# Adaptive layer norm, Mamba selective scan and top-two mixture-of-experts MLP

A Trainium2 kernel in raw Bass, and a series of changes to it. Each change is traced through the code, then its result is given.

The kernel is written with explicit semaphores, and each engine runs its own instruction stream. In the scan phase eight chunks of 16 states pass through a pipeline: the scalar engine forms decays in PSUM, the vector engine drives and scans, GPSIMD weighs each state by C, and the tensor engine sums the products in `pair(6)`, which is banks 6 and 7 of `PS`. `leave` multiplies each finished sum by the gate `szT`, stores it in `uT` and counts it in `yev_done`. After that `outward_y` projects `uT` tile by tile, the vector engine adds the residual and normalises, and `logits` starts the routing in banks 6 and 7. Rows are then scattered to per-expert regions in DRAM, and the experts run over slots with double-buffered tiles.

## The inputs

The reference program's inputs, by name, type and shape:

~~~text
L0_attn_hidden_states: float32 [2, 1024, 256]
L0_attn_Wx: float32 [128, 256]
L0_attn_bx: float32 [128]
L0_attn_Wz: float32 [512, 256]
L0_attn_bz: float32 [512]
L0_attn_conv_w: float32 [512, 1, 4]
L0_attn_conv_b: float32 [512]
L0_attn_WB: float32 [128, 256]
L0_attn_WC: float32 [512, 256]
L0_attn_Wdt_down: float32 [128, 256]
L0_attn_Wdt: float32 [512, 128]
L0_attn_bdt: float32 [512]
L0_attn_A_log: float32 [512, 16]
L0_attn_D: float32 [512]
L0_attn_Wout: float32 [256, 512]
L0_attn_bout: float32 [256]
L0_ffn_gate_kernel: float32 [256, 8]
L0_ffn_w0_kernel: float32 [8, 256, 512]
L0_ffn_w1_kernel: float32 [8, 256, 512]
L0_ffn_wo_kernel: float32 [8, 512, 256]
L0_c: float32 [2, 256]
L0_wmod: float32 [256, 1536]
~~~

## The kernel

This version passes the check below. Parts that the changes do not touch are left out, as marked.

~~~python
import itertools
from contextlib import ExitStack
import numpy as np
import concourse.bass as bass
from concourse import mybir
F32 = mybir.dt.float32
BF16 = mybir.dt.bfloat16
U32 = mybir.dt.uint32
I32 = mybir.dt.int32
ALU = mybir.AluOpType
ACT = mybir.ActivationFunctionType
AX = mybir.AxisListType
P = 128
NB = 2
L = 1024
DM = 256
DIN = 512
DXB = 128
DS = 16
DC = 4
NE = 8
MLP = 512
T = NB * L
NT = T // P
NTB = L // P
KD = DM // P
CH = DIN // P
HF = 512
BLK = P // DS
NG = NB * CH
GS = NG * DS
HC = P // DS
HB = P // (DIN // DXB) // DS
PARTS = 3
KM = MLP // P
LAG = 4
RC = 4
HR = 4
PR = 2
SHARED = (2, 6, 10, 14)
OWN = DS - len(SHARED)
NS = (2 * T - NE) // P + NE
EPS = 1e-5
XW = DM + 5
BX, CB, BDT, DD, BZ, CW, AL = 0, CH, 2 * CH, 3 * CH, 4 * CH, 5 * CH, 5 * CH + CH * DC
NCOL = AL + DIN // BLK
CI8, CIS, CYW, CTRI = P, P + NE, P + NE + NS, P + NE + NS + 2 * P - BLK
SPAIRS = (NS - 3) // 2
RT = T + P
XR = NE * RT + 8 * P
NQ = 4
TQ = NT // NQ
NX = NS - NE
assert NS % 2 and NS - T * 2 // P <= 8
def adaln_mamba_moe(nc, x, cols, rows, consts, sels, cT, wmod, wx, wz, wB, wC, wdd, wdt, wout, gate, w0, w1, wo, out):
    ctx = ExitStack()
    with ctx:
        def sb(name, shape, dt=F32):
            return ctx.enter_context(nc.sbuf_tensor(name, shape, dt))
        def sem(name):
            return ctx.enter_context(nc.semaphore(name))
        xs_dram = nc.dram_tensor("expert_in_scratch", (XR, XW), F32, kind="Internal").ap()
        rows_dram = nc.dram_tensor("mod_rows_scratch", (NB, 4 * DM), F32, kind="Internal").ap()
        B_dram = nc.dram_tensor("B_parts_scratch", (NG, PARTS, 32, L), BF16, kind="Internal").ap()
        A_dram = nc.dram_tensor("A_scratch", (DIN, DS), F32, kind="Internal").ap()
        C_dram = nc.dram_tensor("C_scratch", (NB * DIN, L), F32, kind="Internal").ap()
        du_dram = nc.dram_tensor("du_scratch", (NG, P, L), F32, kind="Internal").ap()
        PS = ctx.enter_context(nc.psum_tensor("PS", [P, 8, HF], F32))
# ... lines 69 to 106 left out
        Y = sb("Y", [P, NB * CH * L])
        POOL = 2 * NE * KD * MLP + NT * XW
        pool = sb("pool", [P, POOL])
        def carve(area, size):
            at = [0]
            def take(n, dt=F32):
                words = n if dt is not BF16 else n // 2
                a = area[:, at[0]:at[0] + words]
                at[0] += words
                assert at[0] <= size, at[0]
                return a if dt is F32 else a.bitcast(dt)
            return take
# ... lines 119 to 214 left out
        B_hi, B_rest, B_mid, B_lo = (sem(n) for n in ("B_hi", "B_rest", "B_mid", "B_lo"))
        B_out, C_out = sem("B_out"), [sem("C_out0"), sem("C_out1")]
        c_over, passed = sem("c_over"), sem("passed")
        sel_done, stk_free = sem("sel_done"), sem("stk_free")
        stk_in, crep_in = [sem("stk_in0"), sem("stk_in1")], [sem(f"crep_in{h}") for h in range(RC)]
        brep_mm, exp_done, dbu_done, ud_done = sem("brep_mm"), sem("exp_done"), sem("dbu_done"), sem("ud_done")
        spread_in, shared_done = sem("spread_in"), sem("shared_done")
        scan_done, prod_done, ysum_done, yev_done = sem("scan_done"), sem("prod_done"), sem("ysum_done"), sem("yev_done")
        d_done, zero_rows, xs_zeroed, z_mm, sz_done = (sem(n) for n in ("d_done", "zero_rows", "xs_zeroed", "z_mm", "sz_done"))
        folded, bout_done = (sem(n) for n in ("folded", "bout_done"))
        regated = sem("regated")
        o_mm, x2_step, stat2_done, aggr2_done, rstd2_done, centred = (
            sem(n) for n in ("o_mm", "x2_step", "stat2_done", "aggr2_done", "rstd2_done", "centred"))
        h2_rows, h2_mm, h2_done, g_mm = (sem(n) for n in ("h2_rows", "h2_mm", "h2_done", "g_mm"))
        route_step, gap_done, ex_done, max_done, index_done, picked, rank_mm, rank_read, count_mm = (
            sem(n) for n in ("route_step", "gap_done", "ex_done", "max_done", "index_done", "picked", "rank_mm", "rank_read", "count_mm"))
        w01_in, wo_in, sent, xg_in = sem("w01_in"), sem("wo_in"), [sem(f"sent{q}") for q in range(NQ)], [sem("xg_in0"), sem("xg_in1")]
        xT_mm, xT_done, h0_mm, h01_mm, sil_done, inter_done = (sem(n) for n in ("xT_mm", "xT_done", "h0_mm", "h01_mm", "sil_done", "inter_done"))
        iT_mm, iT_done, oe_mm, yo_done = (sem(n) for n in ("iT_mm", "iT_done", "oe_mm", "yo_done"))
# ... lines 234 to 238 left out
        def o_bank(t):
            return (4, 5)[t] if t < 2 else (t - 2) % 4
        def by_place(rows):
            return rows.rearrange("(h b) n -> b h n", h=HC)
        def owned_to(k):
            return k - shared_to(k)
        def shared_to(k):
            return sum(j < k for j in SHARED)
        def pair(bank):
            return PS[:, bank:bank + 2, :].rearrange("p a n -> p (a n)")
        x_dram = x.rearrange("(t p) n -> p t n", p=P)
# ... lines 250 to 252 left out
        def _(sp):
            wmod_rows = wmod.rearrange("(k p) n -> p k n", p=P)
            def x_rows(q):
                sp.dma_start(x_tok[:, 4 * q:4 * q + 4, :], x_dram[:, 4 * q:4 * q + 4, :]).then_inc(x_in[q], 16)
# ... lines 257 to 285 left out
            sp.dma_start(grow[:, :, :, :].rearrange("p b i n -> p (b i n)"),
                         rows_dram.rearrange("b n -> (b n)").unsqueeze(0).broadcast_to([P, NB * 4 * DM])).then_inc(grow_in, 16)
            def C_to_dram(b, c):
                sp.wait_ge(C_copied, b * CH + c + 2)
                sp.dma_start(C_dram[b * DIN + c * P:b * DIN + c * P + P, :], C_st[:, c % 2, :]).then_inc(C_out[c % 2], 16)
            def taps_of(c):
                for k in range(DC):
                    sp.dma_start(taps[P // DC * k:P // DC * (k + 1), c % 2, :],
                                 x_pad[P // CH * c:P // CH * (c + 1), k:k + L]).then_inc(taps_in[c % 2], 16)
            def du_to_dram(g):
                sp.wait_ge(du_made, g + 1)
                sp.dma_start(du_dram[g], du_st[g % 2]).then_inc(du_out[g % 2], 16)
# ... lines 298 to 313 left out
            def B_of(g2, r):
                sp.dma_start(stk[0:PARTS * 32, r, :],
                             B_dram[bass.ds(g2 * 2 + r, 1)].rearrange("g a i n -> (g a i) n")).then_inc(stk_in[r], 16)
            def du_of(g2, r):
                sp.dma_start(du[:, r, :], du_dram[bass.ds(g2 * 2 + r, 1)].rearrange("g p n -> (g p) n")).then_inc(du_in[r], 16)
            sp.wait_ge(z_mm, 1)
            sp.wait_ge(B_out, 16 * CH * (1 + NB))
# ... lines 321 to 329 left out
            def emptied(n):
                first = n * RT if n < NE else NE * RT + (n - NE) * P
                sp.dma_start(xs_dram[first:first + P, :], zrow[:, :]).then_inc(xs_zeroed, 16)
            sp.sem_inc(prod_done, RC)
            def w0_of(e):
                sp.wait_ge(exp_done, DS * (e + 1))
                sp.dma_start(w0_sb[:, e], w0[e].rearrange("(k p) n -> p k n", p=P)).then_inc(w01_in, 16)
            def C_of(g2, last):
                for r in range(2):
                    for k in range(DS):
                        sp.wait_ge(prod_done, g2 * (2 * DS) + (r * DS + k + 1))
                        if r == 0 and k == RC // NB:
                            sp.wait_ge(z_mm, NB * CH)
                        sp.dma_start(crep[k % RC],
                                     C_dram.rearrange("(h s) n -> h s n", s=DS)[bass.ds((g2 * 2 + r) * HC, HC), k, :]
                                     .unsqueeze(0).broadcast_to([DS, HC, L])).then_inc(crep_in[k % RC], 16)
                        if last and k % 2:
                            emptied(r * NE + k // 2)
                        if last and k in (3, 7, 11):
                            w0_of(3 * r + k // 4)
                        if k == DS // 2 and not (last and r == 1):
                            sp.wait_ge(stk_free, g2 * 2 + (r + 1))
                            B_of(g2 + r, 1 - r)
                        if k == DS // 2 + 2 and not (last and r == 1):
                            sp.wait_ge(scan_done, g2 * (2 * DS) + (r * DS + 2))
                            du_of(g2 + r, 1 - r)
            for o in du_out:
                sp.wait_ge(o, 16 * (NG // 2))
            sp.wait_ge(z_mm, CH)
            with sp.Fori(0, NG // 2 - 1) as g2:
                C_of(g2, False)
            C_of(NG // 2 - 1, True)
            sp.wait_ge(ysum_done, RC + NG * DS)
            w0_of(NG - 2)
            w0_of(NG - 1)
            for e in range(NE):
                sp.dma_start(w1_sb[:, e], w1[e].rearrange("(k p) n -> p k n", p=P)).then_inc(w01_in, 16)
            sp.wait_ge(yev_done, 1 + NG)
            for e in range(NE):
                sp.dma_start(wo_sb[:, e], wo[e].rearrange("(k p) n -> p k n", p=P)).then_inc(wo_in, 16)
            for q in range(NQ):
                tiles = slice(TQ * q, TQ * q + TQ)
                sp.wait_ge(x2_step, TQ * q + TQ)
                sp.dma_start(out_dram[:, tiles, :], x_tok[:, tiles, :]).then_inc(x2_out, 16)
            def rows_in(first, r):
                sp.dma_start(xg[:, r, :], xs_dram[bass.ds(first, P), :]).then_inc(xg_in[r], 16)
            sp.wait_ge(o_mm, NT)
            sp.wait_ge(ready_known, 1)
# ... lines 378 to 390 left out
            def row_of(slot):
                return sp.value_load(rtab[0:1, bass.ds(slot, 1)], min_val=0, max_val=XR - P)
            with sp.Fori(NE // 2 - 1, SPAIRS) as s2:
                for r in range(2):
                    first = row_of(s2 * 2 + (r + 2))
# ... lines 396 to 403 left out
        def _(pe):
# ... lines 405 to 442 left out
                def project(bank, k_chunks, w, rhs, done):
                    for half in range(2):
                        for k in range(k_chunks):
                            m = pe.matmul(PS[:, bank + half, :], w(k), rhs(k, half), start=k == 0, stop=k == k_chunks - 1)
                    m.then_inc(done, 1)
                def h_cols(k, half):
                    return hT[:, k, bass.ds(b * L + half * HF, HF)]
                def x_of():
                    pe.wait_ge(h_done, NB * 4)
                    pe.wait_ge(u_done, b * CH + 2)
                    project(2, KD, lambda k: wx_sb[:, k, :], h_cols, x_mm)
                def conv(c):
                    pe.wait_ge(taps_in[c % 2], b * (64 * CH // 2) + (16 + 64 * (c // 2 + 1)))
                    pe.wait_ge(u_done, b * CH + (c + 1))
                    if c == 1:
                        pe.wait_ge(xpad_done, b + 1)
                    project(2 * (c % 2), 1, lambda k: w_conv[:, c, :],
                            lambda k, half: taps[:, c % 2, HF * half:HF * half + HF], conv_mm)
                def dd_of():
                    pe.wait_ge(dt_free, b * CH + 1)
                    project(4, KD, lambda k: wdd_sb[:, k, :], h_cols, six_mm)
                def B_of():
                    pe.wait_ge(C_copied, b * CH + 1)
                    project(6, KD, lambda k: wB_sb[:, k, :], h_cols, six_mm)
                def dt_of(c):
                    pe.wait_ge(dt_free, b * CH + (c + 1))
                    if c == 0:
                        pe.wait_ge(placed_w, 1)
                    project(4, 1, lambda k: wdt_sb[:, P * c:P * c + P],
                            lambda k, half: dtd[:, HF * half:HF * half + HF], dt_mm)
# ... lines 473 to 499 left out
            def z_of(n, bank):
                b, c = n // CH, n % CH
                pe.wait_ge(sz_done, n + 1)
                project(bank, KD, lambda k: wz_sb[:, k, P * c:P * c + P],
                        lambda k, half: hT[:, k, b * L + half * HF:b * L + half * HF + HF], z_mm)
# ... lines 505 to 511 left out
            def front(g2, r, k):
# ... lines 513 to 519 left out
                for half in range(2):
                    m = pe.matmul(PS[:, 4 + half, :], sel[0:PARTS * 32, k, :], stk[0:PARTS * 32, r, HF * half:HF * half + HF],
                                  start=True, stop=True)
                m.then_inc(brep_mm, 1)
                if k == DS - 1:
                    pe.wait_ge(brep_mm, n)
                    pe.sem_inc(stk_free, 1)
            def back(g2, r, k):
                if k == 0:
                    pe.wait_ge(yev_done, g2 * 2 + (r + 1))
                    pe.wait_ge(ud_done, g2 * 2 + (r + 1))
                    for half in range(2):
                        pe.matmul(PS[:, 6 + half, :], ident[:, :],
                                  uT[:, bass.ds(g2 * 2 + r, 1), HF * half:HF * half + HF].rearrange("p c n -> p (c n)"),
                                  start=True, stop=False)
                pe.wait_ge(prod_done, g2 * (2 * DS) + (r * DS + k + 1 + RC))
                for half in range(2):
                    m = pe.matmul(PS[:, 6 + half, :], ident[:, :], prod[:, k % PR, HF * half:HF * half + HF],
                                  start=False, stop=k == DS - 1)
                m.then_inc(ysum_done, 1)
            def outward_y(t):
                b, at = t // NTB, t % NTB * P
                if t == 0:
                    pe.wait_ge(folded, 2)
                    pe.wait_ge(yev_done, 1 + CH)
                    pe.wait_ge(dbu_done, 1 + NG * OWN)
                    pe.wait_ge(spread_in, NG * len(SHARED))
                if t in (2, 4):
                    pe.wait_ge(scan_done, 2 + NG * DS - (t == 2))
                if t == NTB:
                    pe.wait_ge(yev_done, 1 + CH * NB)
                if t >= 6:
                    pe.wait_ge(x2_step, t - 3)
                for k in range(CH):
                    m = pe.matmul(PS[:, o_bank(t), 0:DM], uT[:, b * CH + k, at:at + P], (wout0, wout_sb)[b][:, k, :],
                                  start=k == 0, stop=k == CH - 1)
                m.then_inc(o_mm, 1)
            def blocks_of(g2, last):
                for r in range(2):
                    for k in range(DS):
                        if k + LAG < DS:
                            front(g2, r, k + LAG)
                        elif r == 0 or not last:
                            front(g2 + r, 1 - r, k + LAG - DS)
                        ending = last and r == 1 and k >= DS - 3
                        if ending and k == DS - 3:
                            outward_y(0)
                            outward_y(1)
# ... lines 568 to 577 left out
            pe.wait_ge(sz_done, 2 + NG)
            with pe.Fori(0, NG // 2 - 1) as g2:
                blocks_of(g2, False)
            blocks_of(NG // 2 - 1, True)
            def turn_h2(t):
                pe.wait_ge(h2_rows, t + 1)
                if t >= 2:
                    pe.wait_ge(h2_done, t - 1)
                for k in range(KD):
                    m = pe.transpose(PS[:, 4 + t % 2, P * k:P * k + P], h2row[:, t, P * k:P * k + P], ident[:, :])
                m.then_inc(h2_mm, 1)
            def logits(t):
                q, i = t // TQ, t % TQ
                pe.wait_ge(h2_done, t + 1)
                if t == 0:
                    pe.wait_ge(yev_done, 1 + NG)
                if q >= 2 and i == 0:
                    pe.wait_ge(rank_read, q - 1)
                for k in range(KD):
                    m = pe.matmul(PS[:, 6 + q % 2, NE * i:NE * i + NE], h2s[:, t % 2, k, :], gate_sb[:, k, :],
                                  start=k == 0, stop=k == KD - 1)
                m.then_inc(g_mm, 1)
            def ranks(q):
                pe.wait_ge(picked, q + 1)
                for i in range(TQ + (q in (NQ // 2 - 1, NQ - 1))):
# ... lines 603 to 611 left out
            def scored(q):
                first = TQ * q
                turn_h2(first)
                for t in range(first + 1, first + TQ):
                    turn_h2(t)
                    logits(t - 1)
                logits(first + TQ - 1)
            outward_y(TQ + 1)
            for q in range(NQ):
# ... lines 621 to 632 left out
            def turn(s2, r):
                pe.wait_ge(xg_in[r], s2 * 16 + 16)
                pe.wait_ge(xT_done, s2 * 2 + (r + 1))
                for k in range(KD):
                    m = pe.transpose(PS[:, 0, P * k:P * k + P], xg[:, r, P * k:P * k + P], ident[:, :])
                m.then_inc(xT_mm, 1)
            def expert_of(s2, r):
                return pe.value_load(etab[0:1, bass.ds(s2 * 2 + r, 1)], min_val=0, max_val=NE - 1)
# ... lines 641 to 650 left out
            def turn_inter(s2, r):
                pe.wait_ge(inter_done, s2 * 2 + (r + 3))
                pe.wait_ge(iT_done, s2 * 2 + (r + 1))
                for k in range(KM):
                    m = pe.transpose(PS[:, 1, P * k:P * k + P], inter[:, r, P * k:P * k + P], ident[:, :])
                m.then_inc(iT_mm, 1)
# ... lines 657 to 691 left out
        def _(act):
# ... lines 693 to 705 left out
            for c in range(CH):
                act.dma_start(bx_rows[HB * DS * c:HB * DS * c + HB * DS, :],
                              cols[:, BX + c:BX + c + 1].rearrange("(h i s) n -> h i s n", h=HB, s=DS)[:, 0],
                              allow_slow_non_contiguous=True).then_inc(bx_in, 16)
            act.wait_ge(w_conv_mm, 1)
            act.activation(w_conv, PS[:, 2, :].rearrange("p (c m) -> p c m", c=CH), ACT.Copy).then_inc(w_conv_done, 1)
            act.wait_ge(mod_step, 2)
            def decay_rates():
                act.wait_ge(acol_in, 16 * CH)
                for n in range(NB):
                    act.activation(negA[:, n, :], acol[:, :, :].rearrange("p c s -> p (c s)"), ACT.Exp).then_inc(col_done, 1)
            def place_columns(dst, src):
                act.activation(dst.rearrange("p (t b h) -> p t b h", b=DS, h=HC),
                               src.rearrange("p (t h b) -> p t b h", b=DS, h=HC), ACT.Copy).then_inc(placed_w, 1)
            for b in range(NB):
                if b:
# ... lines 722 to 733 left out
            with act.Fori(0, NB) as b:
                def padded():
                    act.wait_ge(x_mm, b + 1)
                    for r in range(2):
                        act.wait_ge(taps_in[r], b * (64 * CH // 2) + 16)
                    act.activation(x_pad[:, DC - 1:DC - 1 + L], pair(2), ACT.Identity, bias=bx_rows[:, :]).then_inc(xpad_done, 1)
                def silu_u(c):
                    act.wait_ge(conv_mm, b * CH + (c + 3))
                    act.activation(uT[:, bass.ds(b * CH + c, 1), :], pair(2 * (c % 2)).unsqueeze(1), ACT.Silu,
                                   bias=col[:, CB + c:CB + c + 1]).then_inc(u_done, 1)
                def softplus_in(c):
                    act.wait_ge(dt_mm, b * CH + (c + 1))
                    act.wait_ge(sp_min, b * CH + (c + 1))
                    act.activation(spa[:, c % 2, :], pair(4), ACT.Abs, bias=bdt2[:, c:c + 1]).then_inc(sp_abs, 1)
                    act.activation(delta[:, bass.ds(b * CH + c, 1), :], pair(4).unsqueeze(1),
                                   ACT.Relu, bias=bdt2[:, c:c + 1]).then_inc(dt_free, 1)
                    act.wait_ge(sp_abs, b * CH + (c + 1))
                    act.activation(spa[:, c % 2, :], spa[:, c % 2, :], ACT.Exp, scale=-1.0).then_inc(sp_exp, 1)
                def ln_w(c):
                    act.wait_ge(sp_w, b * CH + (c + 1))
                    act.activation(spl[:, c % 2, :], spw[:, c % 2, :], ACT.Ln).then_inc(sp_ln, 1)
                act.wait_ge(six_mm, b * 2 + 1)
                act.activation(dtd, pair(4), ACT.Copy).then_inc(six_copied, 1)
                padded()
                softplus_in(0)
                act.wait_ge(six_copied, b * 2 + 2)
                act.activation(B_parts[:, 0, :], B_st, ACT.Copy).then_inc(B_hi, 1)
                softplus_in(1)
                act.wait_ge(B_rest, b + 1)
                act.activation(B_parts[:, 1, :], B_st, ACT.Copy).then_inc(B_mid, 1)
                ln_w(0)
                ln_w(1)
# ... lines 766 to 775 left out
            def spread_rows():
                act.wait_ge(sels_in, 16)
                for j in range(HB):
                    act.activation(sel[0:PARTS * 32].rearrange("p s (b j q) -> p j s b q", j=HB, b=DS)[:, j],
                                   state_rows[0:PARTS * 32, DS * j:DS * j + DS].unsqueeze(2).unsqueeze(3)
                                   .broadcast_to([PARTS * 32, DS, DS, HC // HB]), ACT.Copy).then_inc(sel_done, 1)
            for n in range(NG - 2):
                act.wait_ge(z_mm, n + 1)
                act.activation(szT[:, n, :], pair(2 * (n % 2)), ACT.Silu, bias=col[:, BZ + n % CH:BZ + n % CH + 1]).then_inc(sz_done, 1)
                if n == 1:
                    spread_rows()
# ... lines 787 to 793 left out
            def decays(g2, r, k):
                n = r * DS + k
                act.wait_ge(scan_done, g2 * (2 * DS) + (n + 1))
                act.activation(pair(2 * (k % 2)).unsqueeze(1),
                               delta[:, bass.ds(g2 * 2 + r, 1), :], ACT.Exp,
                               scale=decay[:, bass.ds(g2 * (2 * DS) + n, 1)]).then_inc(exp_done, 1)
            def spread_B(g2, r, k):
                act.wait_ge(brep_mm, g2 * (2 * DS) + (r * DS + k + 1))
                act.activation(spread[:, :], pair(4), ACT.Copy).then_inc(spread_in, 1)
            def skip(g2, r):
                chunk = uT[:, bass.ds(g2 * 2 + r, 1), :]
                act.activation(chunk, chunk, ACT.Copy, scale=Dcol[:, bass.ds(g2 * 2 + r, 1)]).then_inc(ud_done, 1)
            def keep_z(n):
                act.wait_ge(z_mm, n + 1)
                if n == NG - 1:
                    act.wait_ge(du_out[1], 16 * (NG // 2))
                act.activation(szT[:, n, :], pair(6), ACT.Identity, bias=col[:, BZ + n % CH:BZ + n % CH + 1]).then_inc(sz_done, 1)
            def late_silu():
                act.wait_ge(sz_done, 2 + NG)
                act.activation(szT[:, NG - 2:NG, :], szT[:, NG - 2:NG, :], ACT.Silu).then_inc(sz_done, 1)
            def decays_of(g2, first):
                for r in range(2):
                    for k in range(DS):
                        decays(g2, r, k)
                        if first and r == 0 and k == 0:
                            keep_z(NG - 2)
                        if first and r == 0 and k == LAG - 1:
                            keep_z(NG - 1)
                        if first and r == 1 and k == DS // 2:
                            late_silu()
                        if k == 1:
                            skip(g2, r)
                        if k + 1 in SHARED:
                            spread_B(g2, r, k + 1)
            decays_of(0, True)
            with act.Fori(1, NG // 2) as g2:
                decays_of(g2, False)
            def take_h2(t):
                act.wait_ge(h2_mm, t + 1)
                if t >= 2:
                    act.wait_ge(g_mm, t - 1)
                act.activation(h2s[:, t % 2], PS[:, 4 + t % 2, 0:DM].rearrange("p (k n) -> p k n", k=KD), ACT.Copy).then_inc(h2_done, 1)
            def gap_exp(q):
                tiles = slice(TQ * q, TQ * q + TQ)
                act.wait_ge(gap_done, q + 1)
                act.activation(w12[:, 1, tiles], w12[:, 0, tiles], ACT.Exp).then_inc(ex_done, 1)
            for q in range(NQ):
# ... lines 841 to 843 left out
            def take_rows(s2, r):
                act.wait_ge(xT_mm, s2 * 2 + (r + 1))
                act.wait_ge(h01_mm, s2 * 2 + (r + 1))
                act.activation(xgT[:, r], PS[:, 0, 0:DM].rearrange("p (k n) -> p k n", k=KD),
                               ACT.Copy).then_inc(xT_done, 1)
            def silu_h(s2, r):
                act.wait_ge(h0_mm, s2 * 2 + (r + 1))
                act.wait_ge(inter_done, s2 * 2 + (r + 1))
                act.activation(sil[:, r, :], PS[:, 2 + 2 * r, :], ACT.Silu).then_inc(sil_done, 1)
# ... lines 853 to 856 left out
            def tail(e):
                first = act.value_load(tail_row[0:1, e:e + 1], min_val=0, max_val=XR - P)
                act.dma_start(xs_dram[bass.ds(first, P), :], zrow[:, :]).then_inc(tails_out, 16)
            act.wait_ge(tails_known, 1)
            for s2 in range(2):
# ... lines 862 to 874 left out
        def _(dve):
            dve.wait_ge(ident_by_in, 16)
            dve.tensor_reduce(heads, ident_by.rearrange("p (h i s) -> p h s i", h=HB, s=DS), AX.X, ALU.add).then_inc(heads_done, 1)
            def measured_x(q):
                dve.wait_ge(x_in[q], 16)
                for t in range(4 * q, 4 * q + 4):
                    dve.bn_stats(stat[:, t, :], x_tok[:, t, :]).then_inc(stat_done, 1)
            def gathered_x(b):
                for t in range(NTB * b, NTB * b + NTB):
                    dve.wait_ge(stat_done, t + 1)
                    dve.bn_aggr(mv[:, t, :], stat[:, t, :]).then_inc(aggr_done, 1)
# ... lines 886 to 897 left out
            dve.tensor_tensor(conv_by.rearrange("p c (k r) -> p (c k) r", k=DC),
                              heads.rearrange("p h s -> p (h s)").unsqueeze(1).broadcast_to([P, CH * DC, HB * DS]),
                              col[:, CW:CW + CH * DC].unsqueeze(2).broadcast_to([P, CH * DC, HB * DS]), ALU.mult).then_inc(conv_by_done, 1)
            measured_x(1)
            gathered_x(0)
# ... lines 903 to 942 left out
            with dve.Fori(0, NB) as b:
                def one_plus(c):
                    dve.wait_ge(sp_exp, b * CH + (c + 1))
                    dve.tensor_scalar(spw[:, c % 2, :], spa[:, c % 2, :], 1.0, None, ALU.add).then_inc(sp_w, 1)
                def rounding(c):
                    dve.wait_ge(sp_ln, b * CH + (c + 1))
                    dve.scalar_tensor_tensor(spw[:, c % 2, :], spw[:, c % 2, :], -1.0, spa[:, c % 2, :],
                                             ALU.add, ALU.subtract).then_inc(sp_k, 1)
                def delta_of(c):
# ... lines 952 to 957 left out
                    chunk = delta[:, bass.ds(b * CH + c, 1), :]
                    dve.tensor_tensor(chunk, spl[:, c % 2:c % 2 + 1, :], chunk, ALU.add).then_inc(delta_done, 1)
                def copy_C(c):
                    dve.wait_ge(C_mm, b * CH + (c + 1))
                    dve.wait_ge(C_out[c % 2], b * 32 + 16 * (c // 2 + 1))
                    dve.tensor_copy(C_st[:, c % 2, :], pair(6)).then_inc(C_copied, 1)
                one_plus(0)
                dve.wait_ge(six_mm, b * 2 + 2)
                dve.wait_ge(B_out, (b + 1) * (16 * CH))
                dve.tensor_copy(B_st, pair(6)).then_inc(six_copied, 1)
                dve.wait_ge(B_hi, b + 1)
                dve.tensor_tensor(B_st, B_st, B_parts[:, 0, :], ALU.subtract).then_inc(B_rest, 1)
# ... lines 970 to 988 left out
            ga = [grow[:, b, 0, :].unsqueeze(1) for b in range(NB)]
            dve.tensor_tensor(wout0[:, :, :], wout_sb[:, :, :], ga[0].broadcast_to([P, CH, DM]), ALU.mult).then_inc(folded, 1)
            dve.wait_ge(folded, 1)
            dve.tensor_tensor(wout_sb[:, :, :], wout_sb[:, :, :], ga[1].broadcast_to([P, CH, DM]), ALU.mult).then_inc(folded, 1)
            dve.wait_ge(folded, 2)
            for b in range(NB):
                mine = x_tok[:, NTB * b:NTB * b + NTB, :]
                dve.tensor_tensor(grow[:, b, 0, :], grow[:, b, 0, :], row, ALU.mult).then_inc(bout_done, 1)
                dve.wait_ge(bout_done, 2 * b + 1)
                dve.tensor_tensor(mine, mine, ga[b].broadcast_to([P, NTB, DM]), ALU.add).then_inc(bout_done, 1)
            def drive(g2, r, k):
                n = r * DS + k
                if k == 0:
                    dve.wait_ge(du_in[r], g2 * 16 + 16)
                dve.wait_ge(brep_mm, g2 * (2 * DS) + (n + 1))
                dve.wait_ge(scan_done, g2 * (2 * DS) + n)
                dve.tensor_tensor(dbu_of[owned_to(k) % 3], pair(4), du[:, r, :], ALU.mult).then_inc(dbu_done, 1)
            def scan(g2, r, k):
                n = r * DS + k
                dve.wait_ge(exp_done, g2 * (2 * DS) + (n + 1))
                if k in SHARED:
                    driven = spread[:, :]
                    dve.wait_ge(shared_done, g2 * (2 * len(SHARED)) + (r * len(SHARED) + shared_to(k) + 1))
                else:
                    driven = dbu_of[owned_to(k) % 3]
                    dve.wait_ge(dbu_done, g2 * (2 * OWN) + (r * OWN + owned_to(k) + 2))
                dve.wait_ge(prod_done, g2 * (2 * DS) + (n + RC - HR + 1))
                dve.tensor_tensor_scan(hst[:, k % HR, :], pair(2 * (k % 2)), driven, 0.0,
                                       ALU.mult, ALU.add).then_inc(scan_done, 1)
            def leave(g2, r):
                chunk = bass.ds(g2 * 2 + r, 1)
                dve.wait_ge(ysum_done, g2 * (2 * DS) + ((r + 1) * DS + RC))
                dve.tensor_tensor(uT[:, chunk, :], pair(6).unsqueeze(1), szT[:, chunk, :], ALU.mult).then_inc(yev_done, 1)
            def driven_of(g2, first, last):
                for r in range(2):
                    for k in range(1, DS):
                        if k not in SHARED:
                            drive(g2, r, k)
                        if k == LAG and not (first and r == 0):
                            leave(g2 - (1 - r), 1 - r)
                        scan(g2, r, k - 1)
                    if r == 0 or not last:
                        drive(g2 + r, 1 - r, 0)
                    scan(g2, r, DS - 1)
            drive(0, 0, 0)
            driven_of(0, True, False)
            with dve.Fori(1, NG // 2 - 1) as g2:
                driven_of(g2, False, False)
            driven_of(NG // 2 - 1, False, True)
            route = [0]
            def step(ins):
                ins.then_inc(route_step, 1)
                route[0] += 1
            def settled():
                dve.wait_ge(route_step, route[0])
            def route_tables():
                dve.wait_ge(prod_done, RC + NG * DS)
                step(dve.tensor_copy(tri, tri_f[:, :]))
                step(dve.memset(ones, 1.0))
                step(dve.memset(onef, 1.0))
                step(dve.tensor_scalar(e_rows, iota8[:, :], float(RT), None, ALU.mult))
                step(dve.tensor_copy(ef[:, 0:NE], iota8[:, :]))
                step(dve.tensor_copy(etab[:, 0:NE], iota8[:, :]))
            def added_y(t):
                dve.wait_ge(o_mm, t + 1)
                dve.tensor_tensor(x_tok[:, t, :], PS[:, o_bank(t), 0:DM], x_tok[:, t, :], ALU.add).then_inc(x2_step, 1)
            def measured(t):
                dve.wait_ge(x2_step, t + 1)
                dve.bn_stats(stat[:, t, :], x_tok[:, t, :]).then_inc(stat2_done, 1)
            def gathered(t):
                dve.wait_ge(stat2_done, t + 1)
                dve.bn_aggr(mv[:, t, :], stat[:, t, :]).then_inc(aggr2_done, 1)
            def centre(t):
                if t >= TQ:
                    dve.wait_ge(h2_rows, t - TQ + 1)
                dve.wait_ge(aggr2_done, t + 1)
                dve.scalar_tensor_tensor(x2n[:, t % TQ, :], x_tok[:, t, :], mv[:, t, 0:1], grow[:, t // NTB, 2, :],
                                         ALU.subtract, ALU.mult).then_inc(centred, 1)
            def h2_of(t):
                dve.wait_ge(centred, t + 1)
                dve.wait_ge(rstd2_done, 2 * (t // TQ) + 2)
                dve.scalar_tensor_tensor(h2row[:, t, 0:DM], x2n[:, t % TQ, :], rstd[:, t:t + 1], grow[:, t // NTB, 3, :],
                                         ALU.mult, ALU.add).then_inc(h2_rows, 1)
# ... lines 1072 to 1109 left out
            def place_of(q):
                tiles = slice(TQ * q, TQ * q + TQ)
                dve.wait_ge(rank_mm, q + 1)
                step(dve.tensor_tensor(place[:, tiles, :], PS[:, 6 + q % 2, P:P + TQ * NE].rearrange("p (t n) -> p t n", n=NE),
                                       e_rows.unsqueeze(1).broadcast_to([P, TQ, NE]), ALU.add))
                settled()
                dve.sem_inc(rank_read, 1)
                step(dve.tensor_tensor(ohp[:, q], oh[:, q], place[:, tiles, :].unsqueeze(1).broadcast_to([P, 2, TQ, NE]), ALU.mult))
                settled()
                step(dve.tensor_reduce(posf[:, q], ohp[:, q], AX.X, ALU.add))
                settled()
                step(dve.tensor_copy(posu[:, :, tiles], posf[:, q]))
                settled()
                dve.sem_inc(placed, 1)
                if q == NQ // 2 - 1:
                    step(dve.tensor_scalar(late, PS[:, 6 + q % 2, P + TQ * NE:P + TQ * NE + NE], float(P), 1.0,
                                           ALU.is_lt, ALU.add))
                    settled()
                    dve.tensor_copy(ready[:, :], late).then_inc(ready_known, 1)
            def leave_last():
                leave(NG // 2 - 1, 1)
            def residual(q):
                first = TQ * q
                added_y(first)
                for t in range(first + 1, first + TQ):
                    added_y(t)
                    measured(t - 1)
                measured(first + TQ - 1)
                for t in range(first, first + TQ):
                    gathered(t)
            def normal_h2(q):
                for t in range(TQ * q, TQ * q + TQ):
                    centre(t)
                if q == 0:
                    dve.wait_ge(ysum_done, RC + NG * DS)
                for t in range(TQ * q, TQ * q + TQ):
                    h2_of(t)
            residual(0)
            route_tables()
            normal_h2(0)
            leave_last()
            for t in (TQ, TQ + 1):
                added_y(t)
            for t in (TQ, TQ + 1):
                measured(t)
            pick(0)
            weights(0)
            place_of(0)
            added_y(TQ + 2)
            added_y(TQ + 3)
# ... lines 1160 to 1199 left out
            def gate_h(s2, r):
                dve.wait_ge(sil_done, s2 * 2 + (r + 1))
                dve.wait_ge(h01_mm, s2 * 2 + (r + 3))
                dve.wait_ge(iT_mm, s2 * 2 + (r + 1))
                dve.tensor_tensor(inter[:, r, :], sil[:, r, :], PS[:, 3 + 2 * r, :], ALU.mult).then_inc(inter_done, 1)
            def take_inter(s2, r):
                dve.wait_ge(iT_mm, s2 * 2 + (r + 3))
                dve.wait_ge(oe_mm, s2 * 2 + (r + 1))
                dve.tensor_copy(intT[:, r].rearrange("p k n -> p (k n)"), PS[:, 1, :]).then_inc(iT_done, 1)
            def noted_of(s2, r):
# ... lines 1210 to 1216 left out
                dve.tensor_tensor(wtab[:, slot], wsel[:, slot], xg[:, r, DM + 4:DM + 5], ALU.add).then_inc(meta_done, 1)
            def leave(s2, r):
                slot = bass.ds(s2 * 2 + r, 1)
                dve.wait_ge(meta_done, s2 * 8 + 4 * (r + 1))
                dve.wait_ge(yo_done, s2 * 2 + (r + 1))
                dve.scalar_tensor_tensor(gsel[:, r, :], grow[:, 1, 1, :], btab[:, slot], grow[:, 0, 1, :],
                                         ALU.mult, ALU.add).then_inc(gsel_done, 1)
                dve.wait_ge(gsel_done, s2 * 2 + (r + 1))
                dve.wait_ge(oe_mm, s2 * 2 + (r + 3))
                dve.wait_ge(yo_free, s2 * 2 + (r + 1))
                dve.scalar_tensor_tensor(yo[:, r, :], PS[:, 6 + r, 0:DM], wtab[:, slot], gsel[:, r, :],
                                         ALU.mult, ALU.mult).then_inc(yo_done, 1)
# ... lines 1229 to 1249 left out
            take_inter(SPAIRS + 1, 0)
            leave(SPAIRS + 1, 0)
        @block.gpsimd
        def _(gp):
# ... lines 1254 to 1261 left out
            for g in range(NG):
# ... lines 1263 to 1266 left out
                if g >= 2:
                    gp.wait_ge(du_out[g % 2], 16 * (g // 2))
                gp.tensor_tensor(du_st[g % 2], delta[:, g, :], uT[:, g, :], ALU.mult).then_inc(du_made, 1)
            def weigh(g2, r, k):
                n = r * DS + k
                gp.wait_ge(scan_done, g2 * (2 * DS) + (n + 3))
                gp.wait_ge(crep_in[k % RC], g2 * (2 * DS // RC * 16) + (n // RC + 1) * 16)
                gp.wait_ge(ysum_done, g2 * (2 * DS) + (n + RC - PR + 1))
                gp.tensor_tensor(prod[:, k % PR, :], hst[:, k % HR, :], crep[k % RC], ALU.mult).then_inc(prod_done, 1)
            def weighed_of(g2):
                for r in range(2):
                    for k in range(DS):
                        if k + 2 in SHARED:
                            share(g2, r, k + 2)
                        weigh(g2, r, k)
            def share(g2, r, k):
                gp.wait_ge(du_in[r], g2 * 16 + 16)
                gp.wait_ge(spread_in, g2 * (2 * len(SHARED)) + (r * len(SHARED) + shared_to(k) + 1))
                gp.tensor_tensor(spread[:, :], spread[:, :], du[:, r, :], ALU.mult).then_inc(shared_done, 1)
            gp.sem_inc(ysum_done, RC)
            with gp.Fori(0, NG // 2) as g2:
                weighed_of(g2)
            def rstd_of(q):
                tiles = slice(TQ * q, TQ * q + TQ)
                gp.wait_ge(aggr2_done, TQ * q + TQ)
                gp.tensor_scalar(rstd[:, tiles], mv[:, tiles, 1], EPS, None, ALU.add).then_inc(rstd2_done, 1)
                gp.wait_ge(rstd2_done, 2 * q + 1)
                gp.tensor_tensor(rstd[:, tiles], rstd[:, tiles], nhalf[:, tiles], ALU.pow).then_inc(rstd2_done, 1)
            def send(q, part):
                for t, i in list(itertools.product(range(TQ * q, TQ * q + TQ), range(2)))[part]:
                    gp.indirect_dma_start(out=xs_dram, out_offset=bass.IndirectOffsetOnAxis(ap=posu[:, i, t:t + 1], axis=0),
                                          in_=h2row[:, t, :], in_offset=None).then_inc(sent[q], 16)
            rstd_of(0)
            gp.wait_ge(ysum_done, RC + NG * DS)
            gp.memset(h2row[:, 0:NTB, DM + 1], 0.0)
            gp.memset(h2row[:, NTB:NT, DM + 1], 1.0).then_inc(noted, 1)
# ... lines 1303 to 1332 left out
def kernel(**inputs):
# ... lines 1334 to 1339 left out
    def by_channel(v):
        v = v.reshape(CH, P, -1)
        return v.transpose(1, 0, 2).reshape(P, -1)
    def repeated(v):
        v = v.reshape(DXB // DS, 1, DS, -1)
        return _np.broadcast_to(v, (DXB // DS, DIN // DXB, DS, v.shape[-1])).reshape(DIN, -1)
# ... lines 1346 to 1368 left out
    for name, v in arrays.items():
        v = _np.ascontiguousarray(v)
        feeds[f"in_{name}"] = v
        args.append(nc.dram_tensor(f"in_{name}", v.shape, _mybir.dt.from_np(v.dtype), kind="ExternalInput").ap())
    args.append(nc.dram_tensor("out", (T, DM), _mybir.dt.float32, kind="ExternalOutput").ap())
# ... lines 1374 to 1377 left out
~~~

## The check

Each version is built for the chip and then run in the instruction-level simulator with its race detector on. The run must end, and the outputs must be finite and agree with the reference within bounds. A version can fail by a data race (a PSUM bank conflict among them), a semaphore race, a deadlock, NaN or inf, wrong values, a read of memory that it has not written, or a refusal by the build. The simulator fills memory that was never written with NaN and refuses most reads of bytes that still belong to an earlier tile.

## Change 1, to the kernel above

~~~diff
--- before.py
+++ after.py
@@ -589,8 +589,6 @@
             def logits(t):
                 q, i = t // TQ, t % TQ
                 pe.wait_ge(h2_done, t + 1)
-                if t == 0:
-                    pe.wait_ge(yev_done, 1 + NG)
                 if q >= 2 and i == 0:
                     pe.wait_ge(rank_read, q - 1)
                 for k in range(KD):
~~~

The change removes the tensor engine's wait for `yev_done` to reach `1 + NG` before the first `logits` matmul. Two things are to be checked: whether `leave_last` has finished reading `pair(6)` before `logits(0)` writes bank 6 of `PS`, and whether `outward_y` reads the last chunk of `uT` only after `leave_last` has written it.

`leave_last` runs `leave(NG // 2 - 1, 1)` on the vector engine. It waits for `ysum_done` 96 + 32 + 4 = 132, reads `pair(6)`, which is banks 6 and 7, and raises `yev_done` to 9. `logits(0)` writes columns 0 to 7 of bank 6, and its remaining wait is `pe.wait_ge(h2_done, t + 1)`. That count comes from `take_h2(0)`, which needs `turn_h2(0)`, which needs `h2_rows` 1. In `scored(0)` only `turn_h2(1)` stands in between, and it needs `h2_rows` 2.

`h2_of(0)` and `h2_of(1)` belong to `normal_h2(0)`, and the vector engine calls `leave_last()` after it. The matmul can therefore write bank 6 while `leave` has yet to read it or is reading it. The Trainium skill's PSUM page says that a tensor write and a vector read in one bank and quadrant collide, even at disjoint columns, and that the hardware does not arbitrate.

`outward_y` keeps `pe.wait_ge(yev_done, 1 + CH * NB)`, also 9, at tile 8, where chunks 4 to 7 come into use. That place holds, and bank 6 decides.

Verdict: it fails with a data race.

Result: the version failed with a data race.

~~~text
PsumBankConflict: PSUM bank conflict (core 0): PE WRITE(PS) and the earlier DVE READ(PS) both use PSUM bank 6, partitions 0-31, and nothing orders them: the earlier instruction is DVE instruction #388 and engine PE is only synchronized with DVE instructions through #385. Two engines may not access one 2048-byte PSUM bank within the same 32-partition quadrant at the same time, reads included and whether or not their bytes overlap (here partitions 0-127 on DVE and 0-127 on PE): the bank is one single-ported RAM per partition and the hardware does not arbitrate. On trn2 the NEFF runs to completion and NRT reports TRAINIUM_NC_ERROR_TYPE_PSUM_COLLISION (NRT_EXEC_COMPLETED_WITH_ERR, code 1004), a colliding read can return corrupted data and a colliding Activation or DVE write is mostly dropped; measured for every pairing of a PE write, an Activation read or write and a DVE read or write in one block, clean across quadrants and across banks. Order the two with a semaphore wait, or put them on different banks. (neuron-cc's scheduler fences such pairs, in a pass concourse does not run; Tile serializes the accesses to each PSUM bank.)
[cut]
~~~

## Change 2, to the kernel above

~~~diff
--- before.py
+++ after.py
@@ -221,7 +221,7 @@
         spread_in, shared_done = sem("spread_in"), sem("shared_done")
         scan_done, prod_done, ysum_done, yev_done = sem("scan_done"), sem("prod_done"), sem("ysum_done"), sem("yev_done")
         d_done, zero_rows, xs_zeroed, z_mm, sz_done = (sem(n) for n in ("d_done", "zero_rows", "xs_zeroed", "z_mm", "sz_done"))
-        folded, bout_done = (sem(n) for n in ("folded", "bout_done"))
+        folded, gated, bout_done = (sem(n) for n in ("folded", "gated", "bout_done"))
         regated = sem("regated")
         o_mm, x2_step, stat2_done, aggr2_done, rstd2_done, centred = (
             sem(n) for n in ("o_mm", "x2_step", "stat2_done", "aggr2_done", "rstd2_done", "centred"))
@@ -364,7 +364,7 @@
             w0_of(NG - 1)
             for e in range(NE):
                 sp.dma_start(w1_sb[:, e], w1[e].rearrange("(k p) n -> p k n", p=P)).then_inc(w01_in, 16)
-            sp.wait_ge(yev_done, 1 + NG)
+            sp.wait_ge(gated, NG)
             for e in range(NE):
                 sp.dma_start(wo_sb[:, e], wo[e].rearrange("(k p) n -> p k n", p=P)).then_inc(wo_in, 16)
             for q in range(NQ):
@@ -541,7 +541,7 @@
                 b, at = t // NTB, t % NTB * P
                 if t == 0:
                     pe.wait_ge(folded, 2)
-                    pe.wait_ge(yev_done, 1 + CH)
+                    pe.wait_ge(gated, CH)
                     pe.wait_ge(dbu_done, 1 + NG * OWN)
                     pe.wait_ge(spread_in, NG * len(SHARED))
                 if t in (2, 4):
@@ -800,6 +800,11 @@
             def spread_B(g2, r, k):
                 act.wait_ge(brep_mm, g2 * (2 * DS) + (r * DS + k + 1))
                 act.activation(spread[:, :], pair(4), ACT.Copy).then_inc(spread_in, 1)
+            def leave(g2, r):
+                act.wait_ge(ysum_done, g2 * (2 * DS) + ((r + 1) * DS + RC))
+                act.sem_inc(passed, 1)
+                act.activation(uT[:, bass.ds(g2 * 2 + r, 1), :], pair(6).unsqueeze(1),
+                               ACT.Copy).then_inc(yev_done, 1)
             def skip(g2, r):
                 chunk = uT[:, bass.ds(g2 * 2 + r, 1), :]
                 act.activation(chunk, chunk, ACT.Copy, scale=Dcol[:, bass.ds(g2 * 2 + r, 1)]).then_inc(ud_done, 1)
@@ -825,9 +830,12 @@
                             skip(g2, r)
                         if k + 1 in SHARED:
                             spread_B(g2, r, k + 1)
+                        if k == LAG - 1 and not (first and r == 0):
+                            leave(g2 - (1 - r), 1 - r)
             decays_of(0, True)
             with act.Fori(1, NG // 2) as g2:
                 decays_of(g2, False)
+            leave(NG // 2 - 1, 1)
             def take_h2(t):
                 act.wait_ge(h2_mm, t + 1)
                 if t >= 2:
@@ -1015,26 +1023,19 @@
                 dve.wait_ge(prod_done, g2 * (2 * DS) + (n + RC - HR + 1))
                 dve.tensor_tensor_scan(hst[:, k % HR, :], pair(2 * (k % 2)), driven, 0.0,
                                        ALU.mult, ALU.add).then_inc(scan_done, 1)
-            def leave(g2, r):
-                chunk = bass.ds(g2 * 2 + r, 1)
-                dve.wait_ge(ysum_done, g2 * (2 * DS) + ((r + 1) * DS + RC))
-                dve.tensor_tensor(uT[:, chunk, :], pair(6).unsqueeze(1), szT[:, chunk, :], ALU.mult).then_inc(yev_done, 1)
-            def driven_of(g2, first, last):
+            def driven_of(g2, last):
                 for r in range(2):
                     for k in range(1, DS):
                         if k not in SHARED:
                             drive(g2, r, k)
-                        if k == LAG and not (first and r == 0):
-                            leave(g2 - (1 - r), 1 - r)
                         scan(g2, r, k - 1)
                     if r == 0 or not last:
                         drive(g2 + r, 1 - r, 0)
                     scan(g2, r, DS - 1)
             drive(0, 0, 0)
-            driven_of(0, True, False)
-            with dve.Fori(1, NG // 2 - 1) as g2:
-                driven_of(g2, False, False)
-            driven_of(NG // 2 - 1, False, True)
+            with dve.Fori(0, NG // 2 - 1) as g2:
+                driven_of(g2, False)
+            driven_of(NG // 2 - 1, True)
             route = [0]
             def step(ins):
                 ins.then_inc(route_step, 1)
@@ -1126,8 +1127,9 @@
                                            ALU.is_lt, ALU.add))
                     settled()
                     dve.tensor_copy(ready[:, :], late).then_inc(ready_known, 1)
-            def leave_last():
-                leave(NG // 2 - 1, 1)
+            def gate_y(c):
+                dve.wait_ge(yev_done, 1 + c + 1)
+                dve.tensor_tensor(uT[:, c, :], uT[:, c, :], szT[:, c, :], ALU.mult).then_inc(gated, 1)
             def residual(q):
                 first = TQ * q
                 added_y(first)
@@ -1147,7 +1149,7 @@
             residual(0)
             route_tables()
             normal_h2(0)
-            leave_last()
+            gate_y(NG - 1)
             for t in (TQ, TQ + 1):
                 added_y(t)
             for t in (TQ, TQ + 1):
@@ -1273,19 +1275,27 @@
                 gp.wait_ge(crep_in[k % RC], g2 * (2 * DS // RC * 16) + (n // RC + 1) * 16)
                 gp.wait_ge(ysum_done, g2 * (2 * DS) + (n + RC - PR + 1))
                 gp.tensor_tensor(prod[:, k % PR, :], hst[:, k % HR, :], crep[k % RC], ALU.mult).then_inc(prod_done, 1)
-            def weighed_of(g2):
+            def gate_y(g2, r):
+                chunk = bass.ds(g2 * 2 + r, 1)
+                gp.wait_ge(yev_done, g2 * 2 + (r + 2))
+                gp.sem_inc(passed, 1)
+                gp.tensor_tensor(uT[:, chunk, :], uT[:, chunk, :], szT[:, chunk, :], ALU.mult).then_inc(gated, 1)
+            def weighed_of(g2, first):
                 for r in range(2):
                     for k in range(DS):
                         if k + 2 in SHARED:
                             share(g2, r, k + 2)
                         weigh(g2, r, k)
+                        if k == RC + 2 and not (first and r == 0):
+                            gate_y(g2 - (1 - r), 1 - r)
             def share(g2, r, k):
                 gp.wait_ge(du_in[r], g2 * 16 + 16)
                 gp.wait_ge(spread_in, g2 * (2 * len(SHARED)) + (r * len(SHARED) + shared_to(k) + 1))
                 gp.tensor_tensor(spread[:, :], spread[:, :], du[:, r, :], ALU.mult).then_inc(shared_done, 1)
             gp.sem_inc(ysum_done, RC)
-            with gp.Fori(0, NG // 2) as g2:
-                weighed_of(g2)
+            weighed_of(0, True)
+            with gp.Fori(1, NG // 2) as g2:
+                weighed_of(g2, False)
             def rstd_of(q):
                 tiles = slice(TQ * q, TQ * q + TQ)
                 gp.wait_ge(aggr2_done, TQ * q + TQ)
~~~

The change splits `leave`: the scalar engine copies `pair(6)` into `uT`, and `gate_y`, on GPSIMD or for the last chunk the vector engine, multiplies by `szT` and counts `gated`. Two things are to be checked: whether the `leave` and `gate_y` waits form no cycle with `back` and `weigh`, and whether `outward_y(NTB)` reads `uT` only after `gate_y(NG - 1)` has written it.

Number chunks n = 2 * g2 + r. The scalar `leave` of chunk n - 1 stands in block n and waits for `ysum_done` 16n + 4, of which 4 are preset, so it needs sums through chunk n - 1. Those need products of the same chunks. The four `decays` ahead of it need scans through k = 1 of block n, hence products through k = 13 of block n - 1. `back` at k = 0 of chunk n needs `yev_done` n + 1, which that `leave` supplies. GPSIMD's `gate_y` of chunk n - 1 follows `weigh` at k = 6, whose `ysum_done` wait of 16n + 9 lies beyond that `back`, so its own wait is already met. Every wait points to earlier work.

`outward_y(NTB)` waits for `yev_done` 9, which covers only the scalar copy, and for `x2_step` 5. `residual(0)` counts 4, then comes `gate_y(NG - 1)`, and `added_y(TQ)` counts the fifth. The Trainium skill's PSUM page calls the vector queue strict FIFO and has an engine's update fire on completion, so chunk 7 is multiplied before that count. GPSIMD gates chunks 4 to 6 ahead of its last `weigh`, which `ysum_done` 132 needs.

Verdict: it passes the check.

Result: the version passed the check.

## Change 3, on top of change 2

~~~diff
--- before.py
+++ after.py
@@ -547,7 +547,7 @@
                 if t in (2, 4):
                     pe.wait_ge(scan_done, 2 + NG * DS - (t == 2))
                 if t == NTB:
-                    pe.wait_ge(yev_done, 1 + CH * NB)
+                    pe.wait_ge(gated, CH * NB)
                 if t >= 6:
                     pe.wait_ge(x2_step, t - 3)
                 for k in range(CH):
@@ -589,8 +589,6 @@
             def logits(t):
                 q, i = t // TQ, t % TQ
                 pe.wait_ge(h2_done, t + 1)
-                if t == 0:
-                    pe.wait_ge(yev_done, 1 + NG)
                 if q >= 2 and i == 0:
                     pe.wait_ge(rank_read, q - 1)
                 for k in range(KD):
~~~

The change makes `outward_y` at `t == NTB` wait on `gated` instead of `yev_done`, and removes the `yev_done` wait before the first `logits` matmul. Two things are to be checked: whether `gated` reaches `CH * NB` without depending on `outward_y(NTB)`, and whether `h2_done` orders the write of bank 6 by `logits(0)` after the last scalar-engine `leave` has read `pair(6)`.

`gated` receives seven increments from GPSIMD, for chunks 0 to 6, and one from `gate_y(NG - 1)` on the vector engine, which makes CH * NB = 8. `outward_y(NTB)` also waits for `x2_step` 5. `residual(0)` gives 4, and the fifth is `added_y(TQ)`, which the vector engine issues after `gate_y(NG - 1)`. Earlier still, `route_tables` waits for `prod_done` 132, hence for the last `weigh`, and GPSIMD issues all seven of its `gate_y` ahead of that. Whenever `x2_step` is 5, `gated` is already 8, so the new count asks for nothing that tile 8 produces.

Bank 6 now has one late reader, the scalar engine, since both `gate_y` functions read only `uT` and `szT`. The call `leave(NG // 2 - 1, 1)` follows the loop over `decays_of` and precedes `take_h2`, which raises `h2_done`. The Trainium skill's PSUM page calls the scalar queue strict FIFO and has an engine's update fire on completion. `h2_done` 1 therefore comes after the last read of `pair(6)`, and `logits(0)` waits for it before it writes bank 6.

Verdict: it passes the check.

Result: the version passed the check.
